# LSTM, latent causal attention, gated recurrence and routed experts, fused

A Trainium2 kernel in raw Bass, and a series of changes to it. Each change is traced through the code, then its result is given.

PE, the scalar engine, DVE and Pool each run an unrolled queue over the same `STEPS` steps: at step k the LSTM handles token k, the gated recurrence handles token k - `LAG`, and attention and expert work for blocks of `TB` tokens fill the rest of the step. PE issues all matmuls into the PSUM tensors `pL`, `pG`, `pS`, `pV`, `pC`, `pH` and `pY`; the scalar engine applies the table functions, DVE does most of the elementwise work and shares the evacuation of PSUM with the scalar engine, and Pool splits some operands into high and low halves, lays out the queries in `qbd` and takes part in ranking the experts. Attention goes by units: `scores` at `O_S`, `turn_probs` at `O_T`, `values` at `O_V`, with two `qbd` slots chosen by `n % 2` and a single `pS`. Order between the queues comes from semaphores; apart from those for loads and setup, most counts number groups, tokens, units or expert halves.

## The inputs

The reference program's inputs, by name, type and shape:

~~~text
x: float32 [16, 128, 128]
cond_1024: float32 [16, 128]
L0_cond_Wx: float32 [128, 512]
L0_cond_Wh: float32 [128, 512]
L0_cond_b: float32 [512]
L0_attn_Wq: float32 [128, 16, 64]
L0_attn_Wkv_down: float32 [128, 32]
L0_attn_Wk_up: float32 [32, 16, 64]
L0_attn_Wv_up: float32 [32, 16, 64]
L0_attn_Wout: float32 [16, 64, 128]
L0_cond2_Wz: float32 [256, 128]
L0_cond2_bz: float32 [128]
L0_cond2_Wr: float32 [256, 128]
L0_cond2_br: float32 [128]
L0_cond2_Wh: float32 [256, 128]
L0_cond2_bh: float32 [128]
L0_cond2_Wp: float32 [128, 128]
L0_cond2_bp: float32 [128]
L0_ffn_gate_w: float32 [8, 128]
L0_ffn_w1: float32 [8, 128, 512]
L0_ffn_b1: float32 [8, 512]
L0_ffn_w2: float32 [8, 512, 128]
L0_ffn_b2: float32 [8, 128]
~~~

## The kernel

This version passes the check below. Parts that the changes do not touch are left out, as marked.

~~~python
import numpy as np
import concourse.bass as bass
from concourse import mybir
from contextlib import ExitStack
B, T, D = 16, 128, 128
H, HD, LD = 16, 64, 32
E, F = 8, 512
GS = 8
TOK = GS * B
NG = T // GS
TB = 16
NBLK = T // TB
HQ = 4
HG = H // HQ
NU = B // 2
FC = F // 128
NEG = -1.0e30
SH = 256.0
SW = 256.0
SP = SH * SW
LAG = 29
O_S, O_T, O_V = 2, 3, 4
O_P = (9, 12)
O_R = (5, 13)
LAST = T + LAG
E_STEP = (0, 0, 1, 2, 2, 3, 4, 4)
NHID = 8
def unit_at(k, o):
    q, u = divmod(k - o, TB)
    return NU * (q - 1) + u if u < NU and 1 <= q <= NBLK else None
def half_at(k):
    for h, o in enumerate(O_P):
        q, r = divmod(k - o, TB)
        if r == 0 and 1 <= q <= NBLK:
            return 2 * (q - 1) + h
    return None
def route_at(k):
    for tg, o in enumerate(O_R):
        q, r = divmod(k - o, TB)
        if r == 0 and 2 <= q <= NBLK + 1:
            return q - 2, tg
    return None
def up_at(k):
    out = []
    for m in range(NBLK):
        for e in range(E):
            at = LAST + e if m == NBLK - 1 else TB * m + LAG + TB + E_STEP[e]
            if at == k:
                out += [(m, e, 0), (m, e, 1)]
    return out
def down_at(k):
    out = []
    for m in range(NBLK):
        for e in range(E):
            for tg in range(2):
                at = LAST + 1 + e if m == NBLK - 1 else TB * m + LAG + TB + 2 + 2 * e + tg
                if at == k:
                    out.append((m, e, tg))
    return out
STEPS = LAST + 1 + E
def build(nc, a, out):
    f32 = mybir.dt.float32
    f16 = mybir.dt.float16
    bf16 = mybir.dt.bfloat16
    ALU = mybir.AluOpType
    ACT = mybir.ActivationFunctionType
    AX = mybir.AxisListType
    ctx = ExitStack()
    with ctx:
        def sb(name, shape, dt=f32):
            return ctx.enter_context(nc.sbuf_tensor(name, shape, dt))
        def pb(name, shape, dt=f32):
            return ctx.enter_context(nc.psum_tensor(name, shape, dt))
        def sem(name):
            return ctx.enter_context(nc.semaphore(name))
        ident = sb("ident", [128, 128])
        ident16 = sb("ident16", [128, 128], bf16)
        ind32 = sb("ind32", [128, 512])
        ind = sb("ind", [128, 512], bf16)
        gscale = sb("gscale", [128, 2])
        mask32 = sb("mask32", [128, TB])
        cmask = sb("cmask", [128, 4, TB], bf16)
        bias = sb("bias", [128, 2, 128])
        biasP = sb("biasP", [128, 2, 128], bf16)
        b1 = sb("b1", [128, E, FC])
        b2 = sb("b2", [128, E * D])
        b2P = sb("b2P", [128, E * D], bf16)
        onesP = sb("onesP", [128, 128], bf16)
        still = sb("still", [128, 512], bf16)
        lWx = sb("lWx", [128, 4, 128])
        lWh = sb("lWh", [128, 4, 128])
        lWhi = sb("lWhi", [128, 4, 128], f16)
        lWlo = sb("lWlo", [128, 4, 128], f16)
        Wkvd = sb("Wkvd", [128, HQ, LD])
        Wqkhi = sb("Wqkhi", [128, H * LD], f16)
        Wqklo = sb("Wqklo", [128, H * LD], f16)
        Wkvdhi = sb("Wkvdhi", [128, HQ * LD], f16)
        Wkvdlo = sb("Wkvdlo", [128, HQ * LD], f16)
        Wvo = sb("Wvo", [128, HG, D])
        gWx = sb("gWx", [128, 3, 128])
        gWh = sb("gWh", [128, 3, 128])
        gW1 = sb("gW1", [128, 3, 128])
        gW2 = sb("gW2", [128, 3, 128])
        gWhi = sb("gWhi", [128, 2, 128], f16)
        gWlo = sb("gWlo", [128, 2, 128], f16)
        gWp = sb("gWp", [128, 128])
        gateW = sb("gateW", [128, E])
        tri = sb("tri", [128, E, E])
        w1 = sb("w1", [128, E, F])
        w1hi = sb("w1hi", [128, E, F], f16)
        w1lo = sb("w1lo", [128, E, F], f16)
        w2 = sb("w2", [128, E, FC, D])
        xT = sb("xT", [128, T * B])
        x1T = sb("x1T", [128, T * B])
        h0T = sb("h0T", [128, B])
        hhi = sb("hhi", [128, T + 1, B], f16)
        hlo = sb("hlo", [128, T + 1, B], f16)
        g8 = sb("g8", [128, T + 2, B])
        gp = g8[:, T, :]
        ghi = sb("ghi", [128, T, B], f16)
        glo = sb("glo", [128, T, B], f16)
        lT = sb("lT", [128, 5, B])
        lP = sb("lP", [128, 2, B])
        lC = sb("lC", [128, B])
        oK = sb("oK", [128, B])
        hfull = sb("hfull", [128, B])
        gT = sb("gT", [128, 2, B])
        gRZ = sb("gRZ", [128, 2, B])
        gA = sb("gA", [128, B])
        gB = sb("gB", [128, B])
        gC = sb("gC", [128, B])
        latT = sb("latT", [128, B, T])
        lathi = sb("lathi", [128, B, T], f16)
        latlo = sb("latlo", [128, B, T], f16)
        latN = sb("latN", [128, B, LD + 1])
        qh = sb("qh", [128, 2, 2, B, HG, TB], f16)
        qbd = sb("qbd", [128, 2, 2, 4, HQ, 32], f16)
        mx = sb("mx", [128, 4])
        P = sb("P", [128, 3, 4, 128])
        PTs = sb("PTs", [128, 2, 4, 128])
        rs = sb("rs", [128, 4])
        On = sb("On", [128, 4, LD])
        OT = sb("OT", [128, 2, 4, 4, 32])
        hid = sb("hid", [128, NHID, FC, 2 * TOK])
        early = hid[0:HD, :, :, :].rearrange("p s c t -> p (s c t)")
        WqT = early[:, 0:2048].rearrange("p (h d) -> p h d", h=H)
        Wout = early[:, 2048:4096].rearrange("p (h d) -> p h d", h=H)
        WkT = early[:, 4096:4608].rearrange("p (h c) -> p h c", h=H)
        WvT = early[:, 4608:5120].rearrange("p (h c) -> p h c", h=H)
        lg = sb("lg", [128, E])
        lmax = sb("lmax", [128, 1])
        low = sb("low", [128, E])
        th = sb("th", [128, E])
        eq = sb("eq", [128, E, E])
        gt = sb("gt", [128, E, E])
        rank = sb("rank", [128, E])
        den = sb("den", [128, E])
        ex = sb("ex", [128, E])
        picked = sb("picked", [128, E])
        sums = sb("sums", [128, 4])
        gates = sb("gates", [128, 2, 2, E])
        acc = sb("acc", [128, 3, 2, D])
        pL = pb("pL", [128, 4, GS, B])
        pG = pb("pG", [128, 4, GS, B])
        pS = pb("pS", [128, 512])
        pV = pb("pV", [128, 512])
        pC = pb("pC", [128, 512])
        pH = [pb(f"pH{n}", [128, 512]) for n in range(2)]
        pY = pb("pY", [128, 512])
        loaded_b = sem("loaded_b")
        loaded_i = sem("loaded_i")
        loaded_w = sem("loaded_w")
        loaded_lx = sem("loaded_lx")
        loaded_h = sem("loaded_h")
        loaded_x0 = sem("loaded_x0")
        loaded_x = sem("loaded_x")
        loaded_fold = sem("loaded_fold")
        loaded_att = sem("loaded_att")
        loaded_gru = sem("loaded_gru")
        loaded_b2 = sem("loaded_b2")
        loaded_moe = sem("loaded_moe")
        cleared = sem("cleared")
        set_still = sem("set_still")
        set_bias = sem("set_bias")
        set_ind = sem("set_ind")
        set_hi = sem("set_hi")
        set_lo = sem("set_lo")
        set_lwx = sem("set_lwx")
        fold_qk = sem("fold_qk")
        fold_vo = sem("fold_vo")
        set_qk = sem("set_qk")
        set_qklo = sem("set_qklo")
        set_kvd = sem("set_kvd")
        set_vo = sem("set_vo")
        set_mask = sem("set_mask")
        set_gru = sem("set_gru")
        set_b2 = sem("set_b2")
        set_w1 = sem("set_w1")
        l_gates = sem("l_gates")
        l_tanh = sem("l_tanh")
        l_mul = sem("l_mul")
        l_c = sem("l_c")
        l_tc = sem("l_tc")
        l_hi = sem("l_hi")
        l_h = sem("l_h")
        l_lo = sem("l_lo")
        g_rz = sem("g_rz")
        g_tanh = sem("g_tanh")
        g_rh = sem("g_rh")
        g_a = sem("g_a")
        g_cand = sem("g_cand")
        g_c = sem("g_c")
        g_b = sem("g_b")
        g_hi = sem("g_hi")
        g_h = sem("g_h")
        g_lo = sem("g_lo")
        g_prop = sem("g_prop")
        g_p = sem("g_p")
        lat_mm = sem("lat_mm")
        lat_done = sem("lat_done")
        lat_split = sem("lat_split")
        latn_done = sem("latn_done")
        q_mm = sem("q_mm")
        q_hi = sem("q_hi")
        q_lo = sem("q_lo")
        qbd_done = sem("qbd_done")
        s_mm = sem("s_mm")
        mx_done = sem("mx_done")
        sub_done = sem("sub_done")
        exp_done = sem("exp_done")
        pt_mm = sem("pt_mm")
        pt_done = sem("pt_done")
        o_mm = sem("o_mm")
        rs_done = sem("rs_done")
        on_done = sem("on_done")
        ot_done = sem("ot_done")
        proj_mm = sem("proj_mm")
        x1_done = sem("x1_done")
        r_mm = sem("r_mm")
        r_copy = sem("r_copy")
        r_low = sem("r_low")
        r_th = sem("r_th")
        r_cmp = sem("r_cmp")
        r_rank = sem("r_rank")
        r_ranked = sem("r_ranked")
        route = sem("route")
        up_mm = sem("up_mm")
        gelu = sem("gelu")
        down_mm = sem("down_mm")
        acc_done = sem("acc_done")
        stored = [sem(f"stored{n}") for n in range(6)]
        block = ctx.enter_context(nc.Block())
        def whole(t):
            return t[tuple(slice(None) for _ in t.shape)]
        GATE = (slice(0, 3), slice(3, 4))
        HALVES = (0.5, 1.0)
        NCLEAR = 9
        PARTS = (0, 64, 96)
        def S_of(L):
            return pS[:, :].rearrange("p (j t) -> p j t", j=4)[:, :, 0:L]
        V_ = pV[:, 0:256].rearrange("p (j c) -> p j c", j=4)
        def seq(t, p, h):
            return t[:, :].rearrange("p (t b) -> p t b", b=B)[:, TB * p:TB * (p + 1), 8 * h:8 * h + 8].rearrange("p t b -> p b t")
        def keys(p):
            return TB * (p + 1)
        @block.sync
        def _(sp):
            sp.dma_start(whole(lWh), a["lWh"]).then_inc(loaded_w, 16)
            sp.wait_ge(cleared, 3)
            for q in PARTS:
                sp.dma_start(bias[q:q + 4, :, :], a["bias"]).then_inc(loaded_b, 16)
                sp.dma_start(gscale[q:q + 4, :], a["gscale"]).then_inc(loaded_b, 16)
            for q in PARTS:
                sp.dma_start(ind32[q:q + 4, :], a["ind"][0:4, :]).then_inc(loaded_i, 16)
            sp.dma_start(whole(lWx), a["lWx"]).then_inc(loaded_lx, 16)
            for q in range(HQ):
                sp.dma_start(Wkvd[:, q, :], a["Wkvd"]).then_inc(loaded_att, 16)
            sp.dma_start(whole(ident), a["ident"]).then_inc(loaded_att, 16)
            sp.dma_start(whole(mask32), a["mask"]).then_inc(loaded_att, 16)
            for t, name in ((gWh, "gWh"), (gWx, "gWx"), (gWp, "gWp"), (gateW, "gateW")):
                sp.dma_start(whole(t), a[name]).then_inc(loaded_gru, 16)
            sp.wait_ge(cleared, 4)
            for q in PARTS:
                sp.dma_start(b2[q:q + 1, :], a["b2"].rearrange("(o e) d -> o (e d)", o=1)).then_inc(loaded_b2, 16)
            for t, name in ((w1, "w1"), (tri, "tri"), (b1, "b1"), (w2, "w2")):
                sp.dma_start(whole(t), a[name]).then_inc(loaded_moe, 16)
            for m in range(NBLK):
                for tg in range(2):
# ... lines 289 to 295 left out
        def _(pool):
# ... lines 297 to 336 left out
            def split_w1(part):
                e = slice(2 * part, 2 * part + 2)
                if part == 0:
                    pool.wait_ge(loaded_moe, 4 * 16)
                pool.tensor_scalar(w1hi[:, e, :], w1[:, e, :], SW, None, ALU.mult).then_inc(set_w1, 1)
                pool.tensor_scalar(w1[:, e, :], w1[:, e, :], SW, None, ALU.mult).then_inc(set_w1, 1)
                pool.wait_ge(set_w1, 3 * part + 2)
                pool.tensor_tensor(w1lo[:, e, :], w1[:, e, :], w1hi[:, e, :], ALU.subtract).then_inc(set_w1, 1)
            def split_latents(G):
                c = slice(GS * G, GS * G + GS)
                pool.wait_ge(lat_done, G + 1)
                pool.tensor_copy(lathi[:, :, c], latT[:, :, c]).then_inc(lat_split, 1)
                pool.wait_ge(lat_split, 2 * G + 1)
                pool.tensor_tensor(latlo[:, :, c], latT[:, :, c], lathi[:, :, c], ALU.subtract).then_inc(lat_split, 1)
                pool.wait_ge(lat_split, 2 * G + 2)
# ... lines 352 to 364 left out
            def rank_experts(m, tg):
                n = 2 * m + tg
                pool.wait_ge(r_cmp, 2 * n + 1)
                pool.tensor_tensor(eq[:, :, :], eq[:, :, :], tri[:, :, :], ALU.mult).then_inc(r_rank, 1)
                pool.wait_ge(r_cmp, 2 * n + 2)
                pool.wait_ge(r_rank, 2 * n + 1)
                pool.tensor_tensor(gt[:, :, :], gt[:, :, :], eq[:, :, :], ALU.add).then_inc(r_rank, 1)
                pool.wait_ge(r_rank, 2 * n + 2)
            for k in range(STEPS):
                if k % GS == 0 and GS <= k <= T:
                    split_latents(k // GS - 1)
                n = unit_at(k, O_S)
                if unit_at(k + 1, O_S) is not None and (n is None or n + 1 != unit_at(k + 1, O_S)):
                    spread_queries(unit_at(k + 1, O_S))
                if unit_at(k + 2, O_S) is not None and unit_at(k + 1, O_S) is not None:
                    spread_queries(unit_at(k + 2, O_S))
                if k == 12:
                    split_b2()
                if 28 <= k < 32:
                    split_w1(k - 28)
                if route_at(k) is not None:
                    rank_experts(*route_at(k))
        @block.tensor
        def _(pe):
            def mm(o, lhsT, rhs, start=False, stop=True):
                return nc.tensor.matmul(o, lhsT=lhsT, rhs=rhs, start=start, stop=stop, skip_group_check=True)
            def flat(t):
                return t.rearrange("p a b -> p (a b)")
            def keep_warm(n):
                for _ in range(n):
                    mm(pY[:, :], still[:, 0:128], still[:, :], start=True)
            def bank_c(nq, npj, nr):
                if nq:
                    pe.wait_ge(q_lo, 4 * nq)
                if npj:
                    pe.wait_ge(x1_done, npj)
                if nr:
                    pe.wait_ge(r_copy, 2 * nr)
            def before_c(k):
                nq = len([j for j in range(k) if j % GS == 0 and GS <= j <= T])
                npj = len([j for j in range(k) if half_at(j) is not None])
                nr = len([j for j in range(k) if route_at(j) is not None])
                bank_c(nq, npj, nr)
            def l_fill(G):
                if G:
                    pe.wait_ge(l_tanh, GS * G)
                mm(pL[:, :, :, :].rearrange("p g s b -> p (g s b)"), biasP[:, 0, :], ind[:, :], start=True)
                if G == 0:
                    pe.wait_ge(set_lwx, 2)
                    pe.wait_ge(loaded_x0, 16)
                if G == 1:
                    pe.wait_ge(loaded_x, 16)
                for g in range(4):
                    mm(pL[:, g, :, :].rearrange("p s b -> p (s b)"), lWx[:, g, :], xT[:, G * TOK:(G + 1) * TOK])
            def l_step(t):
                s = t % GS
                if t:
                    pe.wait_ge(l_hi, t)
                for g in range(4):
                    mm(pL[:, g, s, :], lWhi[:, g, :], hhi[:, t, :])
                    mm(pL[:, g, s, :], lWlo[:, g, :], hhi[:, t, :])
                if t:
                    pe.wait_ge(l_lo, t)
                for g in range(4):
                    last = mm(pL[:, g, s, :], lWhi[:, g, :], hlo[:, t, :])
                last.then_inc(l_gates, 1)
            def lat_q(G, k):
                hi, lo = (flat(t[:, GS * G + 1:GS * G + GS + 1, :]) for t in (hhi, hlo))
                pe.wait_ge(l_lo, GS * G + GS)
                if G == 0:
                    pe.wait_ge(set_kvd, 2)
                    pe.wait_ge(set_qk, 1)
                    pe.wait_ge(set_qklo, 1)
                if G:
                    pe.wait_ge(lat_done, G)
                before = len([j for j in range(k) if unit_at(j, O_S) is not None])
                if before:
                    pe.wait_ge(sub_done, before)
                mm(pS[:, 0:TOK], Wkvdhi[:, :], hi, start=True)
                mm(pS[:, 0:TOK], Wkvdhi[:, :], lo)
                mm(pS[:, 0:TOK], Wkvdlo[:, :], hi).then_inc(lat_mm, 1)
                before_c(k)
                for g in range(HG):
                    Y, heads = pC[:, TOK * g:TOK * (g + 1)], slice(128 * g, 128 * (g + 1))
                    mm(Y, Wqkhi[:, heads], hi, start=True)
                    mm(Y, Wqkhi[:, heads], lo)
                    last = mm(Y, Wqklo[:, heads], hi)
                last.then_inc(q_mm, 1)
            def scores(n, k):
                p, u = divmod(n, NU)
                L = keys(p)
                if n == 0:
                    pe.wait_ge(set_mask, 2)
                pe.wait_ge(lat_split, 2 * (2 * p + 2))
                pe.wait_ge(qbd_done, HQ * (n + 1))
                pe.wait_ge(lat_done, min(k // GS, NG))
                if n:
                    pe.wait_ge(sub_done, n)
                mm(S_of(L)[:, :, L - TB:L], ident16[:, :], cmask[:, :, :], start=True)
                for j in range(4):
                    b = 2 * u + j // 2
                    S = S_of(L)[:, j, :]
                    mm(S, flat(qbd[:, n % 2, 0, j, :, :]), lathi[:, b, 0:L])
                    mm(S, flat(qbd[:, n % 2, 0, j, :, :]), latlo[:, b, 0:L])
                    last = mm(S, flat(qbd[:, n % 2, 1, j, :, :]), lathi[:, b, 0:L])
                last.then_inc(s_mm, 1)
            def turn_probs(n):
                pe.wait_ge(exp_done, n + 1)
                if n:
                    pe.wait_ge(on_done, n)
                for j in range(4):
                    last = nc.tensor.transpose(pV[:, 128 * j:128 * (j + 1)], P[:, n % 3, j, :], ident[:, :])
                last.then_inc(pt_mm, 1)
            def values(n):
                p, u = divmod(n, NU)
                pe.wait_ge(pt_done, n + 1)
                pe.wait_ge(latn_done, p + 1)
                for j in range(4):
                    last = mm(V_[:, j, 0:LD + 1], PTs[:, n % 2, j, :], latN[:, 2 * u + j // 2, :], start=(j == 0))
                last.then_inc(o_mm, 1)
            def project(hh, k):
                pe.wait_ge(ot_done, 4 * (hh + 1))
                if hh == 0:
                    pe.wait_ge(set_vo, 1)
                before_c(k)
                for g in range(HG):
                    o = OT[:, hh % 2, :, :, :].rearrange("p u (b g) (c t) -> p u b g c t", g=2, c=2)[:, :, :, g // 2, g % 2, :]
                    last = mm(pC[:, 0:TOK], Wvo[:, g, :], o.rearrange("p u b t -> p (u b) t"), start=(g == 0))
                last.then_inc(proj_mm, 1)
            def g_fill(G):
                if G == 0:
                    pe.wait_ge(set_gru, 9)
                else:
                    pe.wait_ge(g_c, GS * G)
                pe.wait_ge(x1_done, 2 * (G // 2) + 2)
                mm(pG[:, :, :, :].rearrange("p g s b -> p (g s b)"), biasP[:, 1, :], ind[:, :], start=True)
                for g in range(3):
                    mm(pG[:, g, :, :].rearrange("p s b -> p (s b)"), gWx[:, g, :], x1T[:, G * TOK:(G + 1) * TOK])
            def g_step(t):
                s = t % GS
                if t % 4 == 0:
                    pe.wait_ge(g_p, t // 4 + 1)
                    for g in range(2):
                        last = mm(pG[:, g, s, :], gW1[:, g, :], gp)
                else:
                    pe.wait_ge(g_hi, t)
                    for g in range(2):
                        mm(pG[:, g, s, :], gWhi[:, g, :], ghi[:, t - 1, :])
                        mm(pG[:, g, s, :], gWlo[:, g, :], ghi[:, t - 1, :])
                    pe.wait_ge(g_lo, t)
                    for g in range(2):
                        last = mm(pG[:, g, s, :], gWhi[:, g, :], glo[:, t - 1, :])
                last.then_inc(g_rz, 1)
            def g_candidate(t):
                pe.wait_ge(g_rh, t + 1)
                W = gW1 if t % 4 == 0 else gW2
                mm(pG[:, 2, t % GS, :], W[:, 2, :], gRZ[:, 0, :]).then_inc(g_cand, 1)
            def g_propagate(t):
                pe.wait_ge(g_h, t + 1)
                mm(pG[:, 3, (t + 1) % GS, :], gWp[:, :], g8[:, t, :]).then_inc(g_prop, 1)
            def route_x(m, tg, k):
                n = 2 * m + tg
                pe.wait_ge(g_h, TB * m + GS * (tg + 1))
                before_c(k)
                mm(pC[:, 0:E], flat(g8[:, TB * m + GS * tg:TB * m + GS * (tg + 1), :]), gateW[:, :], start=True)
                nc.tensor.transpose(pC[:, 128:256], x1T[:, n * TOK:(n + 1) * TOK], ident[:, :]).then_inc(r_mm, 1)
            def expert_up(m, e, cp):
                n = 2 * (E * m + e) + cp
                if n == 0:
                    pe.wait_ge(set_w1, 12)
                pe.wait_ge(g_lo, TB * (m + 1))
                if n >= 2:
                    pe.wait_ge(gelu, 2 * (n - 1))
                hi, lo = (flat(t[:, TB * m:TB * (m + 1), :]) for t in (ghi, glo))
                for c in range(2):
                    Y, cols = pH[cp][:, 256 * c:256 * (c + 1)], slice(128 * (2 * cp + c), 128 * (2 * cp + c + 1))
                    mm(Y, w1hi[:, e, cols], hi, start=(c == 0))
                    mm(Y, w1hi[:, e, cols], lo)
                    last = mm(Y, w1lo[:, e, cols], hi)
                last.then_inc(up_mm, 1)
            def expert_down(m, e, tg):
                n = 2 * (E * m + e) + tg
                pe.wait_ge(gelu, 4 * (E * m + e + 1))
                if n == 0:
                    pe.wait_ge(set_b2, 9)
                else:
                    pe.wait_ge(acc_done, n)
                Y = pY[:, D * tg:D * (tg + 1)]
                mm(Y, onesP[:, :], b2P[:, D * e:D * (e + 1)], start=True)
                for c in range(FC):
                    last = mm(Y, hid[:, e % NHID, c, TOK * tg:TOK * (tg + 1)], w2[:, e, c, :])
                last.then_inc(down_mm, 1)
            pe.wait_ge(set_still, 1)
            keep_warm(20)
            pe.wait_ge(set_bias, 6)
            pe.wait_ge(set_ind, 1)
            l_fill(0)
            pe.wait_ge(set_hi, 3)
            pe.wait_ge(set_lo, 3)
            for k in range(STEPS):
                t, g = k, k - LAG
                ups, downs = up_at(k), down_at(k)
                if 0 <= g < T:
                    g_step(g)
                if t < T:
                    l_step(t)
                if unit_at(k, O_V) is not None:
                    values(unit_at(k, O_V))
                elif half_at(k) is None and ups:
                    expert_up(*ups.pop(0))
                if half_at(k) is not None:
                    project(half_at(k), k)
                if 0 <= g < T:
                    g_candidate(g)
                if k % GS == 0 and GS <= k <= T:
                    lat_q(k // GS - 1, k)
                if unit_at(k, O_S) is not None:
                    scores(unit_at(k, O_S), k)
                while ups or downs:
                    if downs:
                        expert_down(*downs.pop(0))
                    if ups:
                        expert_up(*ups.pop(0))
                if unit_at(k, O_T) is not None:
                    turn_probs(unit_at(k, O_T))
                if route_at(k) is not None:
                    route_x(*route_at(k), k)
                if k == 1:
                    pe.wait_ge(loaded_fold, 4 * 16)
                    for h in range(H):
                        last = mm(pH[0][:, LD * h:LD * (h + 1)], WqT[:, h, :], WkT[:, h, :], start=True)
                    last.then_inc(fold_qk, 1)
                if k == 2:
                    for h in range(H):
                        q, hg = h % HQ, h // HQ
                        last = mm(pH[1][32 * q:32 * q + 32, D * hg:D * (hg + 1)], WvT[:, h, :], Wout[:, h, :], start=True)
                    last.then_inc(fold_vo, 1)
                if k < 18:
                    keep_warm(0 if k in (1, 2) else 4)
                if t % GS == GS - 1 and t + 1 < T:
                    l_fill((t + 1) // GS)
                if (g + 1) % GS == 0 and 0 <= g + 1 < T:
                    g_fill((g + 1) // GS)
                if 0 <= g < T - 1 and g % 4 == 3:
                    g_propagate(g)
        @block.scalar
        def _(act):
            A = nc.scalar.activation
            act.dma_start(whole(h0T), a["h0T"]).then_inc(loaded_h, 16)
            act.dma_start(xT[:, 0:TOK], a["xT"][:, 0:TOK]).then_inc(loaded_x0, 16)
            for t, name in ((WqT, "WqT"), (WkT, "WkT"), (WvT, "WvT"), (Wout, "Wout")):
                act.dma_start(t, a[name]).then_inc(loaded_fold, 16)
            act.dma_start(xT[:, TOK:], a["xT"][:, TOK:]).then_inc(loaded_x, 16)
            act.wait_ge(loaded_w, 16)
            for g, half in zip(GATE, HALVES):
                A(lWhi[:, g, :], lWh[:, g, :], ACT.Copy, scale=half * SW).then_inc(set_hi, 1)
            act.wait_ge(loaded_h, 16)
            A(hhi[:, 0, :], h0T[:, :], ACT.Copy, scale=SH).then_inc(set_hi, 1)
            act.wait_ge(loaded_lx, 16)
            for g, half in zip(GATE, HALVES):
                A(lWx[:, g, :], lWx[:, g, :], ACT.Copy, scale=half * SP).then_inc(set_lwx, 1)
            act.wait_ge(cleared, 5)
            def setup(k):
                if k == 2:
                    act.wait_ge(loaded_att, 6 * 16)
                    A(Wkvdhi[:, :], Wkvd[:, :, :].rearrange("p q c -> p (q c)"), ACT.Copy, scale=SW).then_inc(set_kvd, 1)
                    A(ident16[:, :], ident[:, :], ACT.Copy).then_inc(set_mask, 1)
                    act.wait_ge(fold_qk, 1)
                    A(Wqkhi[:, :], pH[0][:, :], ACT.Copy, scale=SW / HD ** 0.5).then_inc(set_qk, 1)
                if k == 3:
                    act.wait_ge(fold_vo, 1)
                    A(Wvo[:, :, :].rearrange("p g d -> p (g d)"), pH[1][:, :], ACT.Copy).then_inc(set_vo, 1)
                if k == 20:
                    act.wait_ge(loaded_h, 16)
                    A(gp, h0T[:, :], ACT.Copy).then_inc(g_p, 1)
            def q_copy(G):
                par, t0 = (G // 2) % 2, GS * (G % 2)
                act.wait_ge(q_mm, G + 1)
                if G >= 4:
                    act.wait_ge(qbd_done, HQ * NU * (G // 2 - 1))
                A(qh[:, par, 0, :, :, t0:t0 + GS], pC[:, :].rearrange("p (g s b) -> p b g s", g=HG, b=B),
                  ACT.Copy, scale=1.0 / SP).then_inc(q_hi, 1)
            def exps(n):
                L = keys(n // NU)
                act.wait_ge(sub_done, n + 1)
                A(P[:, n % 3, :, 0:L], P[:, n % 3, :, 0:L], ACT.Exp).then_inc(exp_done, 1)
            def pt_copy(n):
                act.wait_ge(pt_mm, n + 1)
                if n >= 2:
                    act.wait_ge(o_mm, n - 1)
                A(PTs[:, n % 2, :, :].rearrange("p j q -> p (j q)"), pV[:, :], ACT.Copy).then_inc(pt_done, 1)
            def activate(m, e, cp):
                n = 2 * (E * m + e) + cp
                act.wait_ge(up_mm, n + 1)
                if n == 0:
                    act.wait_ge(loaded_moe, 4 * 16)
                if cp == 0 and E * m + e >= NHID:
                    act.wait_ge(down_mm, 2 * (E * m + e - NHID + 1))
                for c in range(2):
                    A(hid[:, e % NHID, 2 * cp + c, :], pH[cp][:, 256 * c:256 * (c + 1)], ACT.Gelu,
                      bias=b1[:, e, 2 * cp + c:2 * cp + c + 1], scale=1.0 / SP).then_inc(gelu, 1)
            for k in range(STEPS):
                t, g = k, k - LAG
                ups = up_at(k)
                if 0 <= g < T:
                    act.wait_ge(g_rz, g + 1)
                    A(gT[:, :, :], pG[:, 0:2, g % GS, :], ACT.Tanh, scale=1.0 / SP).then_inc(g_tanh, 1)
                if t < T:
                    act.wait_ge(l_gates, t + 1)
                    A(lT[:, 0:4, :], pL[:, :, t % GS, :], ACT.Tanh, scale=1.0 / SP).then_inc(l_tanh, 1)
                if unit_at(k, O_S + 1) is not None:
                    exps(unit_at(k, O_S + 1))
                if unit_at(k, O_V) is None and half_at(k) is None and ups:
                    activate(*ups.pop(0))
                if 0 <= g < T:
                    act.wait_ge(g_cand, g + 1)
# ... lines 681 to 684 left out
                setup(k)
                if k % GS == 0 and GS <= k <= T:
                    q_copy(k // GS - 1)
                for up in ups:
                    activate(*up)
                if unit_at(k, O_T) is not None:
                    pt_copy(unit_at(k, O_T))
                if route_at(k) is not None:
                    m, tg = route_at(k)
                    act.wait_ge(r_low, 2 * m + tg + 1)
                    A(th[:, :], low[:, :], ACT.Tanh, scale=0.5).then_inc(r_th, 1)
                if 0 <= g < T - 1 and g % 4 == 3:
                    act.wait_ge(g_prop, g // 4 + 1)
                    A(gp, pG[:, 3, (g + 1) % GS, :], ACT.Tanh, scale=1.0 / SP).then_inc(g_p, 1)
        @block.vector
        def _(dve):
            V = nc.vector
# ... lines 702 to 721 left out
            def setup(k):
                if k == 3:
                    dve.wait_ge(set_kvd, 1)
                    V.scalar_tensor_tensor(Wkvdlo[:, :], Wkvd[:, :, :].rearrange("p q c -> p (q c)"), SW, Wkvdhi[:, :],
                                           ALU.mult, ALU.subtract).then_inc(set_kvd, 1)
                    dve.wait_ge(set_qk, 1)
                    V.scalar_tensor_tensor(Wqklo[:, :], pH[0][:, :], SW / HD ** 0.5, Wqkhi[:, :],
                                           ALU.mult, ALU.subtract).then_inc(set_qklo, 1)
                if k == 4:
                    V.tensor_copy(cmask[:, :, :], mask32[:, :].unsqueeze(1).to_broadcast([128, 4, TB])).then_inc(set_mask, 1)
            def lat_copy(G):
                dve.wait_ge(lat_mm, G + 1)
                if G == 0:
                    dve.wait_ge(cleared, NCLEAR)
                V.tensor_scalar(latT[:, :, GS * G:GS * G + GS], pS[:, 0:TOK].rearrange("p (s b) -> p b s", b=B),
                                1.0 / SP, None, ALU.mult).then_inc(lat_done, 1)
            def q_rest(G):
                par, t0 = (G // 2) % 2, GS * (G % 2)
                dve.wait_ge(q_hi, G + 1)
                for g in range(HG):
                    V.scalar_tensor_tensor(qh[:, par, 1, :, g, t0:t0 + GS],
                                           pC[:, TOK * g:TOK * (g + 1)].rearrange("p (s b) -> p b s", b=B), 1.0 / SP,
                                           qh[:, par, 0, :, g, t0:t0 + GS], ALU.mult, ALU.subtract).then_inc(q_lo, 1)
            def turn_latents(p):
                j = p // 2
                rows = slice(32 * j, 32 * j + 32)
                dve.wait_ge(lat_done, 2 * p + 2)
                if p:
                    dve.wait_ge(o_mm, NU * p)
                V.transpose(latN[rows, :, 0:LD], latT[rows, :, 32 * j:32 * j + 32]).then_inc(latn_done, 1)
            def maximum(n):
                dve.wait_ge(s_mm, n + 1)
                V.tensor_reduce(mx[:, :], S_of(keys(n // NU)), AX.X, ALU.max).then_inc(mx_done, 1)
            def subtract(n):
                L = keys(n // NU)
                dve.wait_ge(mx_done, n + 1)
                if n >= 3:
                    dve.wait_ge(pt_mm, n - 2)
                if n == 0:
                    dve.wait_ge(cleared, NCLEAR)
                V.tensor_tensor(P[:, n % 3, :, 0:L], S_of(L), mx[:, :].unsqueeze(2).to_broadcast([128, 4, L]),
                                ALU.subtract).then_inc(sub_done, 1)
            def normalise(n):
                dve.wait_ge(o_mm, n + 1)
                V.reciprocal(rs[:, :].unsqueeze(2), V_[:, :, LD:LD + 1]).then_inc(rs_done, 1)
                dve.wait_ge(rs_done, n + 1)
                V.tensor_tensor(On[:, :, :], V_[:, :, 0:LD], rs[:, :].unsqueeze(2).to_broadcast([128, 4, LD]),
                                ALU.mult).then_inc(on_done, 1)
            def turn_values(n):
                hh, u = divmod(n, 4)
                dve.wait_ge(on_done, n + 1)
                if hh >= 2:
                    dve.wait_ge(proj_mm, hh - 1)
                V.transpose(OT[:, hh % 2, u, :, :], On[:, :, :]).then_inc(ot_done, 1)
            def add_x(hh):
                p, h = divmod(hh, 2)
                dve.wait_ge(proj_mm, hh + 1)
                if hh == 0:
                    dve.wait_ge(loaded_x, 16)
                    dve.wait_ge(loaded_x0, 16)
                V.tensor_tensor(seq(x1T, p, h), pC[:, 0:TOK].rearrange("p (b t) -> p b t", b=8), seq(xT, p, h),
                                ALU.add).then_inc(x1_done, 1)
# ... lines 784 to 820 left out
            def combine(m, e, tg):
                n = 2 * (E * m + e) + tg
                dve.wait_ge(down_mm, n + 1)
                if e == 0:
                    dve.wait_ge(route, 10 * (2 * m + tg + 1))
                    dve.wait_ge(r_copy, 2 * (2 * m + tg + 1))
                else:
                    dve.wait_ge(acc_done, n - 1)
                V.scalar_tensor_tensor(acc[:, m % 3, tg, :], pY[:, D * tg:D * (tg + 1)], gates[:, m % 2, tg, e:e + 1],
                                       acc[:, m % 3, tg, :], ALU.mult, ALU.add).then_inc(acc_done, 1)
            for k in range(STEPS):
                t, g = k, k - LAG
                if 0 <= g < T:
                    at = T if g % 4 == 0 else g - 1
# ... lines 835 to 839 left out
                if t < T:
# ... lines 841 to 844 left out
                    V.scalar_tensor_tensor(lT[:, 4, :], lP[:, 1, :], 0.5, lP[:, 0, :], ALU.mult, ALU.add).then_inc(l_c, 1)
                if unit_at(k, O_V) is not None:
                    normalise(unit_at(k, O_V))
                if 0 <= g < T:
                    dve.wait_ge(g_c, g + 1)
# ... lines 850 to 864 left out
                setup(k)
                if half_at(k) is not None:
                    add_x(half_at(k))
                if k % GS == 0 and GS <= k <= T:
                    lat_copy(k // GS - 1)
                    q_rest(k // GS - 1)
                if k % TB == 1 and TB < k <= T + 1:
                    turn_latents(k // TB - 1)
                if unit_at(k, O_S) is not None:
                    maximum(unit_at(k, O_S))
                    subtract(unit_at(k, O_S))
                if route_at(k - 1) is not None:
                    route_rest(*route_at(k - 1))
                for down in down_at(k):
                    combine(*down)
                if unit_at(k, O_V) is not None:
                    turn_values(unit_at(k, O_V))
                if route_at(k) is not None:
                    route_first(*route_at(k))
def kernel(**inputs):
# ... lines 885 to 888 left out
    gz, gr, gh = x["L0_cond2_Wz"], x["L0_cond2_Wr"], x["L0_cond2_Wh"]
    q = np.arange(128) % TB
    cols = np.arange(4 * TOK) // TOK
    arrays = {
# ... lines 893 to 914 left out
        "gscale": np.array([[0.5, 0.5], [0.5, 0.5], [0.5, 1.0], [1.0, 1.0]], np.float32) * np.float32(SP),
        "mask": np.where(np.arange(TB)[None, :] > q[:, None], np.float32(NEG), np.float32(0)),
        "tri": np.broadcast_to(np.tril(np.ones((E, E), np.float32), -1), (128, E, E)),
    }
    nc = _bacc.Bacc("TRN2", target_bir_lowering=False, num_devices=1)
    given, aps = {}, {}
    for name, v in arrays.items():
        v = np.ascontiguousarray(v)
        given[f"in_{name}"] = v
        aps[name] = nc.dram_tensor(f"in_{name}", v.shape, mybir.dt.from_np(v.dtype), kind="ExternalInput").ap()
    out = nc.dram_tensor("out", ((NG + 2) * TOK, D), mybir.dt.float32, kind="ExternalOutput").ap()
# ... lines 926 to 930 left out
~~~

## The check

Each version is built for the chip and then run in the instruction-level simulator with its race detector on. The run must end, and the outputs must be finite and agree with the reference within bounds. A version can fail by a data race (a PSUM bank conflict among them), a semaphore race, a deadlock, NaN or inf, wrong values, a read of memory that it has not written, or a refusal by the build. The simulator fills memory that was never written with NaN and refuses most reads of bytes that still belong to an earlier tile.

## Change 1, to the kernel above

~~~diff
--- before.py
+++ after.py
@@ -574,11 +574,16 @@
                     expert_up(*ups.pop(0))
                 if half_at(k) is not None:
                     project(half_at(k), k)
+                early_s = unit_at(k, O_V) is not None and unit_at(k, O_S) is not None and k % GS != 0
+                if early_s:
+                    scores(unit_at(k, O_S), k)
+                elif downs and g < T:
+                    expert_down(*downs.pop(0))
                 if 0 <= g < T:
                     g_candidate(g)
                 if k % GS == 0 and GS <= k <= T:
                     lat_q(k // GS - 1, k)
-                if unit_at(k, O_S) is not None:
+                if unit_at(k, O_S) is not None and not early_s:
                     scores(unit_at(k, O_S), k)
                 while ups or downs:
                     if downs:
~~~

The tensor queue now issues `scores` before `g_candidate` on steps that also run `values` and are not multiples of `GS`, and on other steps with `g < T` issues one pending `expert_down` there. Two things are to be checked: whether the `gelu` and `acc_done` counts that the moved `expert_down` awaits are reached without that step's `g_candidate`, and whether each unit's `scores` is issued once with its waits satisfiable there.

For m below 7 `down_at` places (m, e, tg) at step 47 + 16m + 2e + tg, one per step, and `g < T` limits the move to k < 157. Its `gelu` count, 4 * (E * m + e + 1), comes from `activate` at steps 45 + 16m + `E_STEP[e]`, at least two steps earlier. For n > 0, `acc_done` at n comes from the previous `combine`, in DVE's step k - 1; what DVE awaits ahead of it, such as `g_c` and `s_mm`, rests on PE's step k - 1. Neither count needs `g_candidate` of step k.

Unit u of a block sits at step 2 + 16q + u, and `values` overlaps u = 2 to 7. The guards `early_s` and `not early_s` are complementary, so every unit is issued once. For an early unit, `sub_done` at n is from DVE's step k - 1, `qbd_done` from Pool's step k - 2, and the `lat_q` behind `lat_done` at k // 8 belongs to an earlier step. Only u = 6 falls on a multiple of 8, and it stays behind that step's `lat_q`, where there is one.

Verdict: it passes the check.

Result: the version passed the check.

## Change 2, to the kernel above

~~~diff
--- before.py
+++ after.py
@@ -531,7 +531,7 @@
             def expert_up(m, e, cp):
                 n = 2 * (E * m + e) + cp
                 if n == 0:
-                    pe.wait_ge(set_w1, 12)
+                    pe.wait_ge(set_w1, E)
                 pe.wait_ge(g_lo, TB * (m + 1))
                 if n >= 2:
                     pe.wait_ge(gelu, 2 * (n - 1))
~~~

The first `expert_up` now waits for `set_w1` to reach `E`, which is 8, where it waited for 12. Two things are to be checked: whether every `w1hi` and `w1lo` slice that any `expert_up` reads is ordered after its write in `split_w1`, and whether the tensor queue's other waits on Pool work, such as `lat_split` and `qbd_done`, order whatever `set_w1` at 8 leaves uncovered.

Pool calls `split_w1` for parts 0 to 3 at steps 28 to 31, with three `set_w1` increments each. Increment 8 is the second of part 2. A count of 8 therefore covers `w1hi` of experts 0 to 5 and `w1lo` of experts 0 to 3. `w1lo` of experts 4 and 5 (increment 9) and both halves of experts 6 and 7 (10 to 12) lie beyond it.

The first `expert_up` is at PE step 45. At step 34 PE has already issued `scores(8, 34)`, where p is 1 and `pe.wait_ge(lat_split, 2 * (2 * p + 2))` asks for 8. Increments 7 and 8 come from `split_latents(3)` at Pool step 32, behind all four parts. The Trainium skill's "GPSIMD Engine Reference" states that each core finishes its share of one instruction before starting the next, and that an instruction completes when all eight cores are done. `lat_split` at 8 thus implies all twelve writes. The same call's `qbd_done` at 36 adds `spread_queries(8)` of Pool step 33, which is later still.

Verdict: it passes the check.

Result: the version passed the check.

## Change 3, on top of change 1

~~~diff
--- before.py
+++ after.py
@@ -583,7 +583,7 @@
                     g_candidate(g)
                 if k % GS == 0 and GS <= k <= T:
                     lat_q(k // GS - 1, k)
-                if unit_at(k, O_S) is not None and not early_s:
+                if unit_at(k, O_V) is None and unit_at(k, O_S) is not None:
                     scores(unit_at(k, O_S), k)
                 while ups or downs:
                     if downs:
~~~

The later `scores` call is now guarded by `unit_at(k, O_V) is None` in place of `not early_s`. Two things are to be checked: whether the two guards together issue `scores` exactly once for every unit, including steps where `k % GS == 0`, and whether `s_mm` reaches the count that `maximum` awaits for each unit.

In the first block units 0 to 7 sit at steps 18 to 25, and `values` runs at steps 20 to 27. At steps 18 and 19 `unit_at(k, O_V)` is None, so the later call issues units 0 and 1. At steps 20 to 23 and 25 `early_s` is true. At step 24, unit 6, `k % GS` is 0, so `early_s` is false; `unit_at(24, O_V)` is 4, so the later guard is false as well. Neither call issues `scores(6, 24)`, and unit 6 of every block meets the same gap.

Units 0 to 5 leave `s_mm` at 6. In DVE's step 24, `maximum(6)` waits at `dve.wait_ge(s_mm, n + 1)` for 7. On PE the next `scores` call is unit 7 at step 25, and its `pe.wait_ge(sub_done, n)` asks for 7. The seventh `sub_done` belongs to `subtract(6)`, which stands behind `maximum(6)` on DVE. The seventh `s_mm` would come from the last matmul of unit 7, behind that wait on PE. Each queue holds the increment that the other awaits, so both stop.

Verdict: it deadlocks.

Result: the version deadlocked.

~~~text
DeadlockException: Deadlock detected!
simulate(): machine quiescent with 36 timeline(s) still parked — deadlock:
  core 0 I-10527: parked on SemWait { wait: SyncWait { sync_type: semaphore, id: 157, ant_name: Some("s_mm"), wait_mode: sem_ge_imm, wait_value: Some(7), wait_reg: None }, receive_overhead_ns: 7 }
  core 0 I-10529: parked on DeviceAcquire { device: Engine { engine: DVE, component: WAIT_STAGE }, role: OTHER, parts: DeviceParts { mask: 65535, mode: 0 } }
  core 0 I-1497: parked on DeviceAcquire { device: Engine { engine: PE, component: WAIT_STAGE }, role: OTHER, parts: DeviceParts { mask: 65535, mode: 0 } }
  core 0 I-1497: parked on SemWait { wait: SyncWait { sync_type: semaphore, id: 159, ant_name: Some("sub_done"), wait_mode: sem_ge_imm, wait_value: Some(7), wait_reg: None }, receive_overhead_ns: 29 }
[cut]
~~~
